# A change to a kernel

A Trainium2 kernel in Tile for eight cores. Each change is traced through the code before it is run; then its result is given, and at the end why.

## The reference

~~~python
import numpy as np
import jax
import jax.numpy as jnp
def _softmax(x, axis=-1):
    return jax.nn.softmax(x, axis=axis)
def _gelu(x):
    return jax.nn.gelu(x, approximate=True)
def _silu(x):
    return jax.nn.silu(x)
def _sigmoid(x):
    return jax.nn.sigmoid(x)
def _layernorm(x, axis=-1, eps=1e-05):
    m = jnp.mean(x, axis=axis, keepdims=True)
    v = jnp.var(x, axis=axis, keepdims=True)
    return (x - m) / jnp.sqrt(v + eps)
def _scatter_add(tgt, idx, src, axis=0):
    return tgt.at[idx].add(src)
def _segment_sum(src, seg, n):
    return jax.ops.segment_sum(src, seg, n)
kernel_name = 'mk_macaron_d1_jaxref_r8_c54fbb'
def setup_float32(seed: int=0):
    np.random.seed(seed)
    _w = jnp.asarray
    def _L0_attn_setup():
        import jax, jax.numpy as jnp
        import numpy as np
        key = jax.random.key(0)
        ks = jax.random.split(key, 5)
        B, T, D = (4, 512, 128)
        x = jax.random.normal(ks[0], (B, T, D), dtype=jnp.float32)
        Wqkv = jax.random.normal(ks[1], (D, 3 * D), dtype=jnp.float32) * D ** (-0.5)
        bqkv = jax.random.normal(ks[2], (3 * D,), dtype=jnp.float32) * 0.02
        Wout = jax.random.normal(ks[3], (D, D), dtype=jnp.float32) * D ** (-0.5)
        bout = jax.random.normal(ks[4], (D,), dtype=jnp.float32) * 0.02
        return {'x': x, 'Wqkv': Wqkv, 'bqkv': bqkv, 'Wout': Wout, 'bout': bout}
    _L0_attn_in = _L0_attn_setup()
    def _L0_ffn_setup():
        import jax, jax.numpy as jnp
        import numpy as np
        N_EMBD = 128
        NUM_EXPERTS = 8
        TOP_K = 2
        D_FF = 4 * N_EMBD
        B, S = (4, 256)
        key = jax.random.key(0)
        ks = jax.random.split(key, 7)
        scale = lambda fan_in: 1.0 / np.sqrt(fan_in)
        x = jax.random.normal(ks[0], (B, S, N_EMBD), dtype=jnp.float32)
        W_router = jax.random.normal(ks[1], (N_EMBD, NUM_EXPERTS), dtype=jnp.float32) * scale(N_EMBD)
        b_router = jnp.zeros((NUM_EXPERTS,), dtype=jnp.float32)
        W1 = jax.random.normal(ks[2], (NUM_EXPERTS, N_EMBD, D_FF), dtype=jnp.float32) * scale(N_EMBD)
        b1 = jnp.zeros((NUM_EXPERTS, D_FF), dtype=jnp.float32)
        W2 = jax.random.normal(ks[3], (NUM_EXPERTS, D_FF, N_EMBD), dtype=jnp.float32) * scale(D_FF)
        b2 = jnpp = jnp.zeros((NUM_EXPERTS, N_EMBD), dtype=jnp.float32)
        return {'x': x, 'W_router': W_router, 'b_router': b_router, 'W1': W1, 'b1': b1, 'W2': W2, 'b2': b2}
    _L0_ffn_in = _L0_ffn_setup()
    _d = {'L0_attn_x': _L0_attn_in['x'], 'L0_attn_Wqkv': _L0_attn_in['Wqkv'], 'L0_attn_bqkv': _L0_attn_in['bqkv'], 'L0_attn_Wout': _L0_attn_in['Wout'], 'L0_attn_bout': _L0_attn_in['bout'], 'L0_ffn_W_router': _L0_ffn_in['W_router'], 'L0_ffn_b_router': _L0_ffn_in['b_router'], 'L0_ffn_W1': _L0_ffn_in['W1'], 'L0_ffn_b1': _L0_ffn_in['b1'], 'L0_ffn_W2': _L0_ffn_in['W2'], 'L0_ffn_b2': _L0_ffn_in['b2']}
    _x0 = _d['L0_attn_x']
    _d['L0_attn_x'] = jax.random.normal(jax.random.fold_in(jax.random.key(0), 1), (4, 512, 128), dtype=_x0.dtype)
    del _x0
    return _d
def reference_float32(L0_attn_x, L0_attn_Wqkv, L0_attn_bqkv, L0_attn_Wout, L0_attn_bout, L0_ffn_W_router, L0_ffn_b_router, L0_ffn_W1, L0_ffn_b1, L0_ffn_W2, L0_ffn_b2):
    def _L0_attn_ref(x, Wqkv, bqkv, Wout, bout):
        import jax, jax.numpy as jnp
        import numpy as np
        qkv = jnp.einsum('btd,de->bte', x, Wqkv) + bqkv
        q, k, v = jnp.split(qkv, 3, axis=-1)
        q = q / jnp.linalg.norm(q, axis=-1, keepdims=True)
        k = k / jnp.linalg.norm(k, axis=-1, keepdims=True)
        kv = jnp.sum(k * v, axis=-2, keepdims=True)
        out = q * kv
        return jnp.einsum('btd,de->bte', out, Wout) + bout
    def _L0_ffn_ref(x, W_router, b_router, W1, b1, W2, b2):
        import jax, jax.numpy as jnp
        import numpy as np
        N_EMBD = 128
        NUM_EXPERTS = 8
        TOP_K = 2
        D_FF = 4 * N_EMBD
        B, S = (4, 256)
        Bv, Sv, D = x.shape
        flat_x = x.reshape(-1, D)
        T = flat_x.shape[0]
        logits = flat_x @ W_router + b_router
        top_vals, top_idx = jax.lax.top_k(logits, TOP_K)
        neg_inf = jnp.full_like(logits, -jnp.inf)
        sparse_logits = neg_inf.at[jnp.arange(T)[:, None], top_idx].set(top_vals)
        router_weights = jax.nn.softmax(sparse_logits, axis=-1)
        final_output = jnp.zeros_like(flat_x)
        for e in range(NUM_EXPERTS):
            expert_mask = jnp.any(top_idx == e, axis=-1)
            h = jax.nn.relu(flat_x @ W1[e] + b1[e])
            y = h @ W2[e] + b2[e]
            w = router_weights[:, e] * expert_mask.astype(x.dtype)
            final_output = final_output + y * w[:, None]
        return final_output.reshape(Bv, Sv, D)
    x = L0_attn_x
    x = x + 0.5 * _L0_ffn_ref(_layernorm(x, axis=-1), L0_ffn_W_router, L0_ffn_b_router, L0_ffn_W1, L0_ffn_b1, L0_ffn_W2, L0_ffn_b2)
    x = x + _L0_attn_ref(_layernorm(x, axis=-1), L0_attn_Wqkv, L0_attn_bqkv, L0_attn_Wout, L0_attn_bout)
    x = x + 0.5 * _L0_ffn_ref(_layernorm(x, axis=-1), L0_ffn_W_router, L0_ffn_b_router, L0_ffn_W1, L0_ffn_b1, L0_ffn_W2, L0_ffn_b2)
    return x
_drawn_inputs = setup_float32
def setup_float32(seed=0):
    import zlib
    import numpy as np
    out = dict(_drawn_inputs(seed))
    spreads = {'L0_ffn_b_router': (0.0, 0.1), 'L0_ffn_b1': (0.0, 0.1), 'L0_ffn_b2': (0.0, 0.1)}
    factors = {'L0_attn_bqkv': 2.812}
    for name, (base, spread) in spreads.items():
        noise = np.random.default_rng([zlib.crc32(name.encode()), seed]).standard_normal(out[name].shape)
        drawn = base * np.exp(spread * noise) if base else spread * noise
        out[name] = jnp.asarray(drawn.astype(out[name].dtype))
    for name, factor in factors.items():
        out[name] = (out[name] * factor).astype(out[name].dtype)
    return out
def setup_inputs():
    return {k: jnp.asarray(v).astype(jnp.bfloat16) for k, v in setup_float32(0).items()}
def reference(**inputs):
    out = reference_float32(**{k: v.astype(jnp.float32) for k, v in inputs.items()})
    return jax.tree.map(lambda v: v.astype(jnp.bfloat16), out)
~~~

## The kernel

This version passes the check below.

~~~python
from concourse import mybir, bass
from concourse.libnrt import PhysicalAddress, get_dma_mask_from_physical, logical_to_physical_core_id
from concourse.masks import make_identity
BF = mybir.dt.bfloat16
F32 = mybir.dt.float32
ET = mybir.EngineType
POOL = ET.Pool
SP = ET.SP
A = mybir.ActivationFunctionType
ALU = mybir.AluOpType
AX = mybir.AxisListType
ALL = [list(range(8))]
E, D, FF, C = 8, 128, 512, 4
RESERVE = {"H": 3, "Y": 2, "S": 1, "T": 1, "U": 1, "O": 1, "B": 1}
BIAS = (4000, 0)
PEN = (300, 500)
LN2 = 0.6931471805599453
def input_shard_spec():
    return {"L0_attn_x": ("core_a", ("core_b", "hbm"), None)}
def peer(arm, r):
    lg = arm.logical
    ph = logical_to_physical_core_id(lg - lg % 8 + r, arm.node_id_4, trn_type="TRN2")
    pa = PhysicalAddress.from_phys(ph)
    return pa.pnc, pa.rid, get_dma_mask_from_physical(arm.pa.phys, ph)
LAT = {
    "P": {"P": 0, "A": 197, "D": 197, "G": 300},
    "A": {"P": 187, "A": 150, "D": 152, "G": 160},
    "D": {"P": 181, "A": 128, "D": 127, "G": 155},
    "G": {"P": 190, "A": 150, "D": 160, "G": 96},
}
WARM_AT, THROTTLE_AT = 4990, 8400
def pe_time(cols, t):
    if t < WARM_AT:
        return cols * 0.833
    if t < THROTTLE_AT:
        return cols * 0.4167 + 2.5 * max(1, cols // 128)
    return cols * 0.516
class Plan:
    def __init__(self, pools):
        self.ops = []
        self.pools = pools
        self.users = {}
        self.base = 0
    def op(self, engs, fn, deps=(), rel=0, alloc=None, use=(), extra=0, bias=0):
        i = len(self.ops)
        deps = [d for d in deps if d is not None]
        self.ops.append(dict(engs=engs, fn=fn, deps=deps, rel=rel, alloc=alloc, use=list(use), extra=extra, bias=bias + self.base))
        for k in use:
            self.users.setdefault(k, []).append(i)
        return i
    def run(self):
        ops = self.ops
        n = len(ops)
        succ = [[] for _ in range(n)]
        for i, o in enumerate(ops):
            for d in o["deps"]:
                succ[d].append(i)
        def dur(i, e, t):
            v = ops[i]["engs"][e]
            v = v[0] if isinstance(v, tuple) else v
            return pe_time(v, t) if e == "P" else v
        def pen(i, e):
            v = ops[i]["engs"][e]
            return v[1] if isinstance(v, tuple) else 0
        bl = [0.0] * n
        for i in reversed(range(n)):
            o = ops[i]
            best = min(dur(i, e, 1e9) for e in o["engs"])
            tail = 0
            for s in succ[i]:
                lat = min(LAT[e][f] for e in o["engs"] for f in ops[s]["engs"])
                tail = max(tail, lat + bl[s])
            bl[i] = best + o["extra"] + tail
        bl = [b + o["bias"] for b, o in zip(bl, ops)]
        free = {e: 0.0 for e in "PADG"}
        done, eng, slot, start = {}, {}, {}, {}
        slots = {p: [(0.0, None)] * k for p, k in self.pools.items()}
        left = {k: len(v) for k, v in self.users.items()}
        kend = {}
        pending = set(range(n))
        order = []
        while pending:
            cand = []
            for i in pending:
                o = ops[i]
                if any(d not in done for d in o["deps"]):
                    continue
                si, st = None, 0.0
                if o["alloc"]:
                    p = o["alloc"][0]
                    fr = [(s[0], j) for j, s in enumerate(slots[p]) if s[1] is None]
                    if len(fr) < RESERVE[o["alloc"][1][0]]:
                        continue
                    st, si = min(fr)
                for e in o["engs"]:
                    r = max([o["rel"], st] + [done[d] + LAT[eng[d]][e] + ops[d]["extra"] for d in o["deps"]])
                    t = max(r, free[e])
                    cand.append((t, t + dur(i, e, t), i, e, si))
            assert cand, "no operation can run"
            best = {}
            for c in cand:
                if c[2] not in best or c[1] + pen(c[2], c[3]) < best[c[2]][1] + pen(c[2], best[c[2]][3]):
                    best[c[2]] = c
            picks = []
            for e in "PADG":
                ce = [c for c in best.values() if c[3] == e]
                if not ce:
                    continue
                m = min(c[0] for c in ce)
                top = max((c for c in ce if c[0] <= m + 250), key=lambda c: (bl[c[2]], -c[2]))
                fill = [c for c in ce if c[1] <= top[0] + 30 and c[2] != top[2]]
                if top[0] > m and fill:
                    top = max(fill, key=lambda c: (bl[c[2]], -c[2]))
                picks.append(top)
            t, f, i, e, si = min(picks, key=lambda c: (c[0], -bl[c[2]]))
            o = ops[i]
            pending.discard(i)
            start[i], done[i], eng[i], free[e] = t, f, e, f
            if o["alloc"]:
                p, k = o["alloc"]
                slots[p][si] = (0.0, k)
                slot[k] = (p, si)
            for k in o["use"]:
                left[k] -= 1
                kend[k] = max(kend.get(k, 0), f)
                if left[k] == 0:
                    p, j = slot[k]
                    slots[p][j] = (kend[k] + 187, None)
            order.append(i)
        order.sort(key=lambda i: (start[i], done[i]))
        return order, start, done, eng, slot
def kernel(tc, ins, outs):
    nc = tc.nc
    x = ins["L0_attn_x"]
    out = outs[0]
    with (
        tc.sbuf_pool(name="cst", bufs=1) as cst,
        tc.psum_pool(name="ps", bufs=1) as psp,
    ):
        cnt = [0]
        def sb(shape, dt, name):
            cnt[0] += 1
            return cst.tile(shape, dt, name=f"{name}_{cnt[0]}")
        xa = sb([128, 2, D], BF, "xa")
        xb = [xa[:, t, :] for t in range(2)]
        w1 = sb([128, E, FF], BF, "w1")
        w1p = sb([128, E, FF], BF, "w1p")
        w2 = sb([128, E, C * D], BF, "w2")
        wr = sb([128, E], BF, "wr")
        wrh = sb([128, E], BF, "wrh")
        wrl = sb([128, E], BF, "wrl")
        b2r = sb([E, D], BF, "b2r")
        boutb = sb([128, D], BF, "boutb")
        wqkv = sb([128, 3 * D], BF, "wqkv")
        wqc = sb([128, 3 * D], BF, "wqc")
        bqb = sb([128, 3 * D], BF, "bqb")
        wout = sb([128, D], BF, "wout")
        nc.scalar.preload_act_table_set("natural_log_exp_and_others")
        nc.gpsimd.dma_start(out=wr[:], in_=ins["L0_ffn_W_router"][:, :])
        nc.sync.dma_start(out=xa[:], in_=x.rearrange("t p d -> p t d"))
        for e in range(E):
            nc.sync.dma_start(out=w1[:, e, :], in_=ins["L0_ffn_W1"][e])
        for e in range(E):
            nc.sync.dma_start(out=w2[:, e], in_=ins["L0_ffn_W2"][e].rearrange("(p c) d -> p (c d)", c=C))
        nc.sync.dma_start(out=wqkv[:], in_=ins["L0_attn_Wqkv"][:, :])
        nc.sync.dma_start(out=bqb[:], in_=ins["L0_attn_bqkv"][:].unsqueeze(0).to_broadcast([128, 3 * D]))
        nc.sync.dma_start(out=wout[:], in_=ins["L0_attn_Wout"][:, :])
        nc.sync.dma_start(out=boutb[:], in_=ins["L0_attn_bout"][:].unsqueeze(0).to_broadcast([128, D]))
        ident = sb([128, 128], BF, "ident")
        make_identity(nc, ident[:])
        msub = sb([128, 128], BF, "msub")
        cen = sb([128, 128], BF, "cen")
        nc.gpsimd.affine_select(out=msub[:], in_=ident[:], compare_op=ALU.not_equal, fill=-1.0, base=-127,
                                pattern=[[0, 128]], channel_multiplier=1)
        nc.gpsimd.dma_start(out=w1p[127:128, :, :], in_=ins["L0_ffn_b1"][:, :].unsqueeze(0))
        nc.gpsimd.dma_start(out=wrh[127:128, :], in_=ins["L0_ffn_b_router"][:].unsqueeze(0))
        nc.gpsimd.tensor_scalar(cen[:], ident[:], -1.0 / 128, None, op0=ALU.add)
        nc.gpsimd.dma_start(out=b2r[:], in_=ins["L0_ffn_b2"][:, :])
        warm = sb([128, 512], BF, "warm")
        nc.vector.memset(warm[:], 0.0)
        eps = sb([128, 2], F32, "eps")
        nc.vector.memset(eps[:, 0:1], 1e-5)
        nc.vector.memset(eps[:, 1:2], -LN2)
        nc.vector.memset(wrl[:], 0.0)
        kva = [sb([128, 4], F32, "kva") for t in range(2)]
        gat = [sb([128, 8, D], BF, "gat") for t in range(2)]
        yo = [sb([128, D], BF, "yo") for t in range(2)]
        plan = Plan({"G": 7})
        op = plan.op
        where = {}
        tiles = {}
        scratch = psp.tile([128, 512], F32, name="scratch", offset=7 * 2048)
        def ps(k):
            if k not in tiles:
                bf = k[0] == "T"
                tiles[k] = psp.tile([128, 1024 if bf else 512], BF if bf else F32, name=f"ps{k}", offset=2048 * where[k][1])
            return tiles[k][:, 0:128] if k[0] in "TYOB" else tiles[k][:]
        def evac(e, dst, src):
            if e == "A":
                nc.scalar.copy(dst, src)
            else:
                nc.vector.tensor_copy(dst, src)
        def mm(o, l, r, start=True, stop=True):
            nc.tensor.matmul(o, l, r, start=start, stop=stop)
        T_W1 = [2700 + 397 * e for e in range(E)]
        T_W2 = [5980 + 397 * e for e in range(E)]
        T_QKV, T_SM = 9300, 3700
        folded = [None] * E
        keyc = [0]
        def key(p):
            keyc[0] += 1
            return f"{p}{keyc[0]}"
        def fold(e):
            k = key("H")
            m = op({"P": 512}, lambda _: mm(ps(k), msub[:], w1[:, e, :]), rel=T_W1[e], alloc=("G", k))
            folded[e] = op({"A": 478, "D": 598}, lambda g: evac(g, w1p[0:127, e, :], ps(k)[0:127, :]), [m], use=[k])
        def fold_router():
            k = key("S")
            m = op({"P": 8}, lambda _: mm(ps(k)[:, 0:E], msub[:], wr[:]), rel=T_SM, alloc=("G", k))
            a = op({"D": 73}, lambda _: nc.vector.tensor_copy(wrh[0:127, :], ps(k)[0:127, 0:E]), [m], use=[k])
            b = op({"D": 77}, lambda _: nc.vector.tensor_tensor(wrl[0:127, :], ps(k)[0:127, 0:E], wrh[0:127, :], op=ALU.subtract), [a], use=[k])
            return a, b
        def fold_qkv():
            k = key("H")
            m = op({"P": 384}, lambda _: mm(ps(k)[:, 0:384], cen[:], wqkv[:]), rel=T_QKV, alloc=("G", k))
            return op({"A": 371, "D": 465}, lambda g: evac(g, wqc[:], ps(k)[:, 0:384]), [m], use=[k])
        def transposed(src, dep, name, engs={"A": 158, "D": 131}):
            k = key("T")
            dst = sb([128, D], BF, name)
            m = op({"P": 128}, lambda _: nc.tensor.transpose(ps(k), src[:], ident[:]), dep, alloc=("G", k))
            return dst, op(engs, lambda g: evac(g, dst[:], ps(k)), [m], use=[k])
        def head(xin, dep, rel=0):
            s = {}
            st = sb([128, 6], F32, "st")
            mv = sb([128, 2], F32, "mv")
            sc = sb([128, 4], F32, "sc")
            fb = sb([128, D], BF, "fb")
            lo = sb([128, D], BF, "lo")
            a = op({"D": 202}, lambda _: nc.vector.bn_stats(st[:], xin), dep, rel=rel)
            b = op({"D": 75}, lambda _: nc.vector.bn_aggr(mv[:], st[:]), [a])
            c = op({"A": 188}, lambda _: nc.scalar.activation(sc[:, 0:1], mv[:, 1:2], A.Ln, bias=eps[:, 0:1]), [b])
            d = op({"A": 94}, lambda _: nc.scalar.activation(fb[:, 127:128], sc[:, 0:1], A.Exp, scale=0.5), [c])
            f = op({"D": 190}, lambda _: nc.vector.tensor_scalar(fb[:, 0:127], xin[:, 0:127], mv[:, 0:1], None, op0=ALU.subtract), [b])
            s["fT"], s["fTi"] = transposed(fb, [d, f], "fT")
            g = op({"A": 94}, lambda _: nc.scalar.activation(sc[:, 1:2], sc[:, 0:1], A.Exp, scale=0.5), [c])
            h = op({"A": 94}, lambda _: nc.scalar.activation(sc[:, 2:3], sc[:, 0:1], A.Exp, scale=-0.5), [c])
            h2 = op({"A": 188}, lambda _: nc.scalar.activation(sc[:, 3:4], sc[:, 0:1], A.Exp, scale=-0.5, bias=eps[:, 1:2]), [c])
            l1 = op({"D": 261}, lambda _: nc.vector.scalar_tensor_tensor(lo[:, 0:127], xin[:, 0:127], mv[:, 0:1], fb[:, 0:127], op0=ALU.subtract, op1=ALU.subtract), [f])
            l2 = op({"D": 66}, lambda _: nc.vector.tensor_tensor(lo[:, 127:128], sc[:, 1:2], fb[:, 127:128], op=ALU.subtract), [g, d])
            s["lT"], lti = transposed(lo, [l1, l2], "lT")
            k = key("S")
            fT, lT = s["fT"], s["lT"]
            def logits(_):
                q = ps(k)[:, 0:E]
                mm(q, fT[:], wrh[:], True, False)
                mm(q, fT[:], wrl[:], False, False)
                mm(q, lT[:], wrh[:], False, True)
            lg = op({"P": 120}, logits, [s["fTi"], lti, *wr_ready], alloc=("G", k))
            top = sb([128, 8], F32, "top")
            nv = sb([128, 1], F32, "nv")
            ex = sb([128, E], F32, "ex")
            mk = sb([128, E], F32, "mk")
            sm = sb([128, 1], F32, "sm")
            w = sb([128, E], F32, "w")
            wb = sb([128, E], BF, "wb")
            q1 = op({"D": 73}, lambda _: nc.vector.max(out=top[:], in_=ps(k)[:, 0:E]), [lg], use=[k])
            q2 = op({"D": 130}, lambda _: nc.vector.tensor_scalar(nv[:], top[:, 0:1], sc[:, 2:3], -1.0, op0=ALU.mult, op1=ALU.mult), [q1, h])
            q3 = op({"A": 244}, lambda _: nc.scalar.activation(ex[:], ps(k)[:, 0:E], A.Exp, bias=nv[:], scale=sc[:, 2:3]), [q2], use=[k])
            q4 = op({"D": 138}, lambda _: nc.vector.scalar_tensor_tensor(mk[:], ps(k)[:, 0:E], top[:, 1:2], ex[:], op0=ALU.is_ge, op1=ALU.mult, accum_out=sm[:]), [q3], use=[k])
            q4 = op({"D": 75}, lambda _: nc.vector.reciprocal(sm[:], sm[:]), [q4])
            q5 = op({"D": 140}, lambda _: nc.vector.tensor_scalar(w[:], mk[:], sm[:], sc[:, 3:4], op0=ALU.mult, op1=ALU.mult), [q4, h2])
            q6 = op({"D": 140}, lambda _: nc.vector.tensor_scalar(wb[:], mk[:], sm[:], 0.5, op0=ALU.mult, op1=ALU.mult), [q4], bias=-1500)
            k2 = key("T")
            wt = sb([E, D], BF, "wt")
            q7 = op({"P": 128}, lambda _: nc.tensor.transpose(ps(k2)[0:E, :], wb[:], ident[:]), [q6], alloc=("G", k2), bias=-1500)
            q8 = op({"A": 158, "D": 131}, lambda g: evac(g, wt[:], ps(k2)[0:E, :]), [q7], use=[k2], bias=-1500)
            s.update(w=w, wi=q5, wt=wt, wti=q8)
            return s
        def moe(s, xin, xdep, dst_bf, keep, dpen=0):
            fT, fTi = s["fT"], s["fTi"]
            acc = sb([128, D], F32, "acc")
            last = xdep
            for e in range(E):
                kh, ky = key("H"), key("Y")
                h = sb([128, C, 128], BF, "h")
                wv = w1p[:, e, :].rearrange("d (p c) -> d c p", c=C)
                def up(_, kh=kh, wv=wv):
                    for c in range(C):
                        mm(ps(kh)[:, c * 128:(c + 1) * 128], wv[:, c, :], fT[:])
                def relu(g, kh=kh, h=h):
                    hv = h[:].rearrange("p c t -> p (c t)")
                    if g == "A":
                        nc.scalar.activation(hv, ps(kh), A.Relu)
                    else:
                        nc.vector.tensor_scalar(hv, ps(kh), 0.0, None, op0=ALU.max)
                def down(_, ky=ky, h=h, e=e):
                    for c in range(C):
                        mm(ps(ky), h[:, c, :], w2[:, e, c * D:(c + 1) * D], c == 0, c == C - 1)
                a = op({"P": 512}, up, [fTi, folded[e]], alloc=("G", kh))
                b = op({"A": 478, "D": (598, dpen)}, relu, [a], use=[kh])
                c_ = op({"P": 512}, down, [b], rel=T_W2[e], alloc=("G", ky))
                wv_ = s["w"][:, e:e + 1]
                if e == E - 1:
                    kb = key("B")
                    bm = op({"P": 128}, lambda _, kb=kb: mm(ps(kb), s["wt"][:], b2r[:]), [s["wti"]], rel=T_SM, alloc=("G", kb))
                    last = op({"D": 202}, lambda _, kb=kb: nc.vector.tensor_tensor(acc[:], ps(kb), acc[:], op=ALU.add), [bm, last], use=[kb])
                    fin = op({"D": 263}, lambda _, ky=ky: nc.vector.scalar_tensor_tensor(dst_bf[:], ps(ky), wv_, acc[:], op0=ALU.mult, op1=ALU.add), [c_, last], use=[ky])
                    full = None
                    if keep:
                        full = op({"D": 263}, lambda _, ky=ky: nc.vector.scalar_tensor_tensor(acc[:], ps(ky), wv_, acc[:], op0=ALU.mult, op1=ALU.add), [c_, last, fin], use=[ky])
                    return acc, fin, full
                src = xin if e == 0 else acc[:]
                last = op({"D": 263}, lambda _, ky=ky, wv_=wv_, src=src: nc.vector.scalar_tensor_tensor(acc[:], ps(ky), wv_, src, op0=ALU.mult, op1=ALU.add), [c_, s["wi"], last], use=[ky])
        def attn(cc, t, x1b, acc, fin, full):
            xT, xTi = transposed(x1b, [fin], "xT")
            ku = key("U")
            m = op({"P": 384}, lambda _: mm(ps(ku)[:, 0:384], xT[:], wqc[:]), [xTi, qkv_ready], alloc=("G", ku))
            bs = sb([128, 6], F32, "bs")
            mv = sb([128, 2], F32, "mva")
            sc = sb([128, 4], F32, "sca")
            ss = sb([128, 2], F32, "ss")
            rr = sb([128, 2], F32, "rr")
            rkb = sb([128, 1], BF, "rkb")
            kb = sb([128, D], BF, "kb")
            vb = sb([128, D], BF, "vb")
            qb = sb([128, D], BF, "qb")
            jk = sb([128, D], BF, "jk")
            jq = sb([128, D], BF, "jq")
            P = sb([128, D], BF, "P")
            x1o = sb([128, D], F32, "x1o")
            a = op({"D": 202}, lambda _: nc.vector.bn_stats(bs[:], x1b[:]), [fin])
            b = op({"D": 75}, lambda _: nc.vector.bn_aggr(mv[:], bs[:]), [a])
            c = op({"A": 188}, lambda _: nc.scalar.activation(sc[:, 0:1], mv[:, 1:2], A.Ln, bias=eps[:, 0:1]), [b])
            s_ = op({"A": 94}, lambda _: nc.scalar.activation(sc[:, 1:2], sc[:, 0:1], A.Exp, scale=0.5), [c])
            ve = op({"D": 66}, lambda _: nc.vector.tensor_scalar(sc[:, 3:4], mv[:, 1:2], 1e-5, None, op0=ALU.add), [b])
            def affine(dst, j):
                return lambda _: nc.vector.scalar_tensor_tensor(dst[:], bqb[:, j * D:(j + 1) * D], sc[:, 1:2], ps(ku)[:, j * D:(j + 1) * D], op0=ALU.mult, op1=ALU.add)
            k_ = op({"D": 263}, affine(kb, 1), [m, s_], use=[ku])
            v_ = op({"D": 263}, affine(vb, 2), [m, s_], use=[ku])
            sq = op({"A": 293}, lambda _: nc.scalar.activation(jk[:], kb[:], A.Square, accum_out=ss[:, 0:1]), [k_])
            p_ = op({"D": 135}, lambda _: nc.vector.tensor_tensor(P[:], kb[:], vb[:], op=ALU.mult), [k_, v_])
            l_ = op({"A": 188}, lambda _: nc.scalar.activation(rr[:, 0:1], ss[:, 0:1], A.Ln, scale=sc[:, 3:4]), [sq, ve])
            r_ = op({"A": 94}, lambda _: nc.scalar.activation(rkb[:], rr[:, 0:1], A.Exp, scale=-0.5), [l_])
            kk = key("S")
            kv = op({"P": 60}, lambda _: mm(ps(kk)[:, 0:1], P[:], rkb[:]), [p_, r_], alloc=("G", kk))
            cp = op({"D": 65}, lambda _: nc.vector.tensor_copy(kva[t][:, 0:1], ps(kk)[:, 0:1]), [kv], use=[kk])
            xc = op({"G": 400}, lambda _: exchange(cc, t), [cp], extra=90)
            q_ = op({"D": 263}, affine(qb, 0), [m, s_], use=[ku])
            qs = op({"A": 293}, lambda _: nc.scalar.activation(jq[:], qb[:], A.Square, accum_out=ss[:, 1:2]), [q_])
            ql = op({"A": 94}, lambda _: nc.scalar.activation(rr[:, 1:2], ss[:, 1:2], A.Ln), [qs])
            qe = op({"A": 94}, lambda _: nc.scalar.activation(rr[:, 1:2], rr[:, 1:2], A.Exp, scale=-0.5), [ql])
            qT, qTi = transposed(qb, [q_], "qT")
            xo = op({"D": 202}, lambda _: nc.vector.tensor_tensor(x1o[:], acc[:], boutb[:], op=ALU.add), [full])
            kvs = sb([128, 1], F32, "kvs")
            wos = sb([128, D], BF, "wos")
            x2 = sb([128, D], F32, "x2")
            g1 = op({"D": 73}, lambda _: nc.vector.tensor_reduce(kvs[:], kva[t][:], axis=AX.X, op=ALU.add), [xc])
            g2 = op({"D": 163}, lambda _: nc.vector.tensor_scalar(wos[:], wout[:], kvs[:], None, op0=ALU.mult), [g1])
            ko = key("O")
            g3 = op({"P": 128}, lambda _: mm(ps(ko), qT[:], wos[:]), [g2, qTi], alloc=("G", ko))
            g4 = op({"D": 263}, lambda _: nc.vector.scalar_tensor_tensor(x2[:], ps(ko), rr[:, 1:2], x1o[:], op0=ALU.mult, op1=ALU.add), [g3, qe, xo], use=[ko])
            return x2, g4
        def exchange(cc, t):
            for arm in tc.SwitchCoreId([POOL], n=512):
                r = arm.logical % 8
                trs = []
                taken = 0
                for j in range(3):
                    dst = r - r % 4 + (r % 4 + j + 1) % 4
                    pid, rid, m = peer(arm, dst)
                    free = [i for i in range(16) if (m & ~taken) >> i & 1][:4]
                    mask = sum(1 << i for i in free)
                    taken |= mask
                    trs.append(bass.RemoteDMATransfer(
                        srcs=[bass.Src(kva[t][:, 0:1])],
                        dsts=[bass.Dst(kva[t][:, j + 1:j + 2], rid=rid, pnc=pid, write_sem=cc.sems[t].sem)],
                        dma_engine_mask=mask))
                cc.remote_dma_fused(trs)
            cc.wait_inc(cc.sems[t], 12, acquire=[kva[t][:, 1:4]])
        def send_out(cc, t):
            for arm in tc.SwitchCoreId([POOL, SP], n=512):
                r = arm.logical % 8
                pid, rid, m = peer(arm, 0)
                cc.remote_dma(gat[t][:, r, :], yo[t][:], remote_sem=cc.sems[2 + t], pid=pid, routing_id=rid, dma_engine_mask=m)
                if r == 0:
                    cc.wait_inc(cc.sems[2 + t], 4 * 16 + 4 * 8, acquire=[gat[t][:]])
                    for g in range(2):
                        nc.sync.dma_start(
                            out=out[2 * g + t].rearrange("(q p) d -> p q d", p=128),
                            in_=gat[t][:, 4 * g:4 * g + 4, :])
        with tc.collective(replica_groups=ALL, shared_outs=[kva[0][:, 1:4], kva[1][:, 1:4], gat[0][:], gat[1][:]], sems=4) as cc:
            wr_ready = fold_router()
            s1 = []
            for t in range(2):
                plan.base = BIAS[t]
                s1.append(head(xb[t], [], rel=2250))
            plan.base = BIAS[0]
            for e in range(E):
                fold(e)
            qkv_ready = fold_qkv()
            x2 = []
            for t in range(2):
                plan.base = BIAS[t]
                x1b = sb([128, D], BF, "x1b")
                acc, fin, full = moe(s1[t], xb[t], None, x1b, True, PEN[0])
                x2.append(attn(cc, t, x1b, acc, fin, full))
            for t in range(2):
                plan.base = BIAS[t]
                s2 = head(x2[t][0][:], [x2[t][1]])
                _, fin, _ = moe(s2, x2[t][0][:], x2[t][1], yo[t], False, PEN[1])
                op({"G": 300}, lambda _, t=t: send_out(cc, t), [fin], extra=5000)
            order, start, done, eng, slot = plan.run()
            where.update(slot)
            print("PLAN end", max(done.values()), "busy", {e: round(sum(done[i] - start[i] for i in order if eng[i] == e)) for e in "PADG"})
            for i in order:
                print("PLANROW", eng[i], round(start[i]), round(done[i] - start[i]))
            pe = [i for i in order if eng[i] == "P"]
            gap = {}
            prev = 600.0
            for i in pe:
                room = start[i] - prev
                if room > 350:
                    gap[i] = (prev, room)
                prev = done[i]
            with tc.manual_schedule(engines={ET.PE, ET.Activation, ET.DVE, ET.Pool, ET.SP}):
                for i in order:
                    if i in gap:
                        prev, room = gap[i]
                        k = int((room - 120) * (0.7 if prev > WARM_AT else 1.0) / pe_time(256, prev))
                        for _ in range(k):
                            mm(scratch[:, 0:128], warm[:, 0:128], warm[:, 0:128])
                            mm(scratch[:, 0:128], warm[:, 0:128], warm[:, 0:128])
                    plan.ops[i]["fn"](eng[i])
~~~

## The check

Each version is built for the chip and then run in the instruction-level simulator with its race detector on. The run must end, and the outputs must be finite and agree with the reference within bounds. A version can fail by a data race, a semaphore race, a deadlock, NaN or inf, wrong values, a read of memory that it has not written, or a refusal by the build. The simulator fills memory that was never written with NaN and refuses most reads of bytes that still belong to an earlier tile. Tile gives a tile its slot at its first write; tiles of one tag take their slots in the order in which the code first writes them, while other ready work may be reordered; a deadlock over slots is found when the kernel is built.

## Change 1, to the kernel above

~~~diff
--- before.py
+++ after.py
@@ -11,7 +11,7 @@
 AX = mybir.AxisListType
 ALL = [list(range(8))]
 E, D, FF, C = 8, 128, 512, 4
-RESERVE = {"H": 3, "Y": 2, "S": 1, "T": 1, "U": 1, "O": 1, "B": 1}
+RESERVE = {"H": 3, "Y": 2, "S": 1, "T": 1, "U": 1, "O": 1, "B": 1, "F": 1}
 BIAS = (4000, 0)
 PEN = (300, 500)
 LN2 = 0.6931471805599453
@@ -22,6 +22,10 @@
     ph = logical_to_physical_core_id(lg - lg % 8 + r, arm.node_id_4, trn_type="TRN2")
     pa = PhysicalAddress.from_phys(ph)
     return pa.pnc, pa.rid, get_dma_mask_from_physical(arm.pa.phys, ph)
+def quarters(m):
+    bits = [i for i in range(16) if m >> i & 1]
+    k = len(bits) // 4
+    return [sum(1 << i for i in bits[j * k:(j + 1) * k]) for j in range(4)]
 LAT = {
     "P": {"P": 0, "A": 197, "D": 197, "G": 300},
     "A": {"P": 187, "A": 150, "D": 152, "G": 160},
@@ -149,6 +153,8 @@
         wr = sb([128, E], BF, "wr")
         wrh = sb([128, E], BF, "wrh")
         wrl = sb([128, E], BF, "wrl")
+        wrf = sb([128, E], F32, "wrf")
+        brb = sb([128, E], BF, "brb")
         b2r = sb([E, D], BF, "b2r")
         boutb = sb([128, D], BF, "boutb")
         wqkv = sb([128, 3 * D], BF, "wqkv")
@@ -156,34 +162,38 @@
         bqb = sb([128, 3 * D], BF, "bqb")
         wout = sb([128, D], BF, "wout")
         nc.scalar.preload_act_table_set("natural_log_exp_and_others")
-        nc.gpsimd.dma_start(out=wr[:], in_=ins["L0_ffn_W_router"][:, :])
-        nc.sync.dma_start(out=xa[:], in_=x.rearrange("t p d -> p t d"))
-        for e in range(E):
-            nc.sync.dma_start(out=w1[:, e, :], in_=ins["L0_ffn_W1"][e])
-        for e in range(E):
-            nc.sync.dma_start(out=w2[:, e], in_=ins["L0_ffn_W2"][e].rearrange("(p c) d -> p (c d)", c=C))
+        nc.sync.dma_start(out=xa[:, 0, :], in_=x[0].rearrange("(p i) d -> i p d", i=4))
+        for lo, hi in ((0, 1), (1, 2), (2, 4), (4, 6), (6, 8)):
+            nc.sync.dma_start(out=w1[:, lo:hi, :], in_=ins["L0_ffn_W1"][lo:hi].rearrange("e d f -> d e f"))
+            if lo == 0:
+                nc.sync.dma_start(out=xa[:, 1, :], in_=x[1].rearrange("(p i) d -> i p d", i=4))
+        for lo, hi in ((0, 1), (1, 2), (2, 4), (4, 6), (6, 7), (7, 8)):
+            nc.sync.dma_start(out=w2[:, lo:hi, :], in_=ins["L0_ffn_W2"][lo:hi].rearrange("e (p c) d -> p e (c d)", c=C))
         nc.sync.dma_start(out=wqkv[:], in_=ins["L0_attn_Wqkv"][:, :])
         nc.sync.dma_start(out=bqb[:], in_=ins["L0_attn_bqkv"][:].unsqueeze(0).to_broadcast([128, 3 * D]))
         nc.sync.dma_start(out=wout[:], in_=ins["L0_attn_Wout"][:, :])
         nc.sync.dma_start(out=boutb[:], in_=ins["L0_attn_bout"][:].unsqueeze(0).to_broadcast([128, D]))
         ident = sb([128, 128], BF, "ident")
-        make_identity(nc, ident[:])
+        idf = sb([128, 128], F32, "idf")
         msub = sb([128, 128], BF, "msub")
         cen = sb([128, 128], BF, "cen")
-        nc.gpsimd.affine_select(out=msub[:], in_=ident[:], compare_op=ALU.not_equal, fill=-1.0, base=-127,
-                                pattern=[[0, 128]], channel_multiplier=1)
-        nc.gpsimd.dma_start(out=w1p[127:128, :, :], in_=ins["L0_ffn_b1"][:, :].unsqueeze(0))
-        nc.gpsimd.dma_start(out=wrh[127:128, :], in_=ins["L0_ffn_b_router"][:].unsqueeze(0))
-        nc.gpsimd.tensor_scalar(cen[:], ident[:], -1.0 / 128, None, op0=ALU.add)
-        nc.gpsimd.dma_start(out=b2r[:], in_=ins["L0_ffn_b2"][:, :])
+        with tc.manual_schedule(engines={ET.Pool}):
+            make_identity(nc, ident[:])
+            nc.gpsimd.affine_select(out=msub[:], in_=ident[:], compare_op=ALU.not_equal, fill=-1.0, base=-127,
+                                    pattern=[[0, 128]], channel_multiplier=1)
+            nc.gpsimd.dma_start(out=w1p[127:128, :, :], in_=ins["L0_ffn_b1"][:, :].unsqueeze(0))
+            nc.gpsimd.dma_start(out=wr[:], in_=ins["L0_ffn_W_router"][:, :])
+            nc.gpsimd.dma_start(out=brb[:], in_=ins["L0_ffn_b_router"][:].unsqueeze(0).to_broadcast([128, E]))
+            nc.gpsimd.dma_start(out=b2r[:], in_=ins["L0_ffn_b2"][:, :])
+            nc.gpsimd.tensor_copy(idf[:], ident[:])
         warm = sb([128, 512], BF, "warm")
         nc.vector.memset(warm[:], 0.0)
+        nc.vector.tensor_scalar(cen[:], ident[:], -1.0 / 128, None, op0=ALU.add)
         eps = sb([128, 2], F32, "eps")
         nc.vector.memset(eps[:, 0:1], 1e-5)
         nc.vector.memset(eps[:, 1:2], -LN2)
-        nc.vector.memset(wrl[:], 0.0)
         kva = [sb([128, 4], F32, "kva") for t in range(2)]
-        gat = [sb([128, 8, D], BF, "gat") for t in range(2)]
+        gat = [sb([128, 2, 4, D], BF, "gat") for t in range(2)]
         yo = [sb([128, D], BF, "yo") for t in range(2)]
         plan = Plan({"G": 7})
         op = plan.op
@@ -194,7 +204,7 @@
             if k not in tiles:
                 bf = k[0] == "T"
                 tiles[k] = psp.tile([128, 1024 if bf else 512], BF if bf else F32, name=f"ps{k}", offset=2048 * where[k][1])
-            return tiles[k][:, 0:128] if k[0] in "TYOB" else tiles[k][:]
+            return tiles[k][:, 0:128] if k[0] in "TYOBF" else tiles[k][:]
         def evac(e, dst, src):
             if e == "A":
                 nc.scalar.copy(dst, src)
@@ -202,9 +212,9 @@
                 nc.vector.tensor_copy(dst, src)
         def mm(o, l, r, start=True, stop=True):
             nc.tensor.matmul(o, l, r, start=start, stop=stop)
-        T_W1 = [2700 + 397 * e for e in range(E)]
-        T_W2 = [5980 + 397 * e for e in range(E)]
-        T_QKV, T_SM = 9300, 3700
+        T_W1 = [2700, 3100, 3850, 3850, 4600, 4600, 5350, 5350]
+        T_W2 = [5750, 6150, 6900, 6900, 7650, 7650, 8050, 8450]
+        T_QKV, T_SM = 8800, 4000
         folded = [None] * E
         keyc = [0]
         def key(p):
@@ -216,46 +226,50 @@
             folded[e] = op({"A": 478, "D": 598}, lambda g: evac(g, w1p[0:127, e, :], ps(k)[0:127, :]), [m], use=[k])
         def fold_router():
             k = key("S")
-            m = op({"P": 8}, lambda _: mm(ps(k)[:, 0:E], msub[:], wr[:]), rel=T_SM, alloc=("G", k))
-            a = op({"D": 73}, lambda _: nc.vector.tensor_copy(wrh[0:127, :], ps(k)[0:127, 0:E]), [m], use=[k])
-            b = op({"D": 77}, lambda _: nc.vector.tensor_tensor(wrl[0:127, :], ps(k)[0:127, 0:E], wrh[0:127, :], op=ALU.subtract), [a], use=[k])
-            return a, b
+            m = op({"P": 8}, lambda _: mm(ps(k)[:, 0:E], cen[:], wr[:]), rel=T_SM, alloc=("G", k))
+            a = op({"D": 73}, lambda _: nc.vector.tensor_copy(wrf[:], ps(k)[:, 0:E]), [m], use=[k])
+            b = op({"D": 73}, lambda _: nc.vector.tensor_copy(wrh[:], ps(k)[:, 0:E]), [m], use=[k])
+            c = op({"D": 77}, lambda _: nc.vector.tensor_tensor(wrl[:], ps(k)[:, 0:E], wrh[:], op=ALU.subtract), [b], use=[k])
+            return a, c
         def fold_qkv():
             k = key("H")
             m = op({"P": 384}, lambda _: mm(ps(k)[:, 0:384], cen[:], wqkv[:]), rel=T_QKV, alloc=("G", k))
             return op({"A": 371, "D": 465}, lambda g: evac(g, wqc[:], ps(k)[:, 0:384]), [m], use=[k])
-        def transposed(src, dep, name, engs={"A": 158, "D": 131}):
-            k = key("T")
-            dst = sb([128, D], BF, name)
-            m = op({"P": 128}, lambda _: nc.tensor.transpose(ps(k), src[:], ident[:]), dep, alloc=("G", k))
+        def transposed(src, dep, name, engs={"A": 158, "D": 131}, f32=False, odt=BF):
+            k = key("F" if f32 else "T")
+            dst = sb([128, D], odt, name)
+            m = op({"P": 512 if f32 else 128}, lambda _: nc.tensor.transpose(ps(k), src, (idf if f32 else ident)[:]), dep, alloc=("G", k))
             return dst, op(engs, lambda g: evac(g, dst[:], ps(k)), [m], use=[k])
-        def head(xin, dep, rel=0):
+        def head(xin, dep, rel=0, f32=False):
             s = {}
             st = sb([128, 6], F32, "st")
             mv = sb([128, 2], F32, "mv")
             sc = sb([128, 4], F32, "sc")
             fb = sb([128, D], BF, "fb")
-            lo = sb([128, D], BF, "lo")
             a = op({"D": 202}, lambda _: nc.vector.bn_stats(st[:], xin), dep, rel=rel)
             b = op({"D": 75}, lambda _: nc.vector.bn_aggr(mv[:], st[:]), [a])
             c = op({"A": 188}, lambda _: nc.scalar.activation(sc[:, 0:1], mv[:, 1:2], A.Ln, bias=eps[:, 0:1]), [b])
             d = op({"A": 94}, lambda _: nc.scalar.activation(fb[:, 127:128], sc[:, 0:1], A.Exp, scale=0.5), [c])
             f = op({"D": 190}, lambda _: nc.vector.tensor_scalar(fb[:, 0:127], xin[:, 0:127], mv[:, 0:1], None, op0=ALU.subtract), [b])
-            s["fT"], s["fTi"] = transposed(fb, [d, f], "fT")
+            s["fT"], s["fTi"] = transposed(fb[:], [d, f], "fT")
+            h = op({"A": 94}, lambda _: nc.scalar.activation(sc[:, 2:3], sc[:, 0:1], A.Exp, scale=-0.5), [c])
+            h2 = op({"G": 175}, lambda _: nc.gpsimd.tensor_scalar(sc[:, 3:4], sc[:, 2:3], 0.5, None, op0=ALU.mult), [h])
             g = op({"A": 94}, lambda _: nc.scalar.activation(sc[:, 1:2], sc[:, 0:1], A.Exp, scale=0.5), [c])
-            h = op({"A": 94}, lambda _: nc.scalar.activation(sc[:, 2:3], sc[:, 0:1], A.Exp, scale=-0.5), [c])
-            h2 = op({"A": 188}, lambda _: nc.scalar.activation(sc[:, 3:4], sc[:, 0:1], A.Exp, scale=-0.5, bias=eps[:, 1:2]), [c])
-            l1 = op({"D": 261}, lambda _: nc.vector.scalar_tensor_tensor(lo[:, 0:127], xin[:, 0:127], mv[:, 0:1], fb[:, 0:127], op0=ALU.subtract, op1=ALU.subtract), [f])
-            l2 = op({"D": 66}, lambda _: nc.vector.tensor_tensor(lo[:, 127:128], sc[:, 1:2], fb[:, 127:128], op=ALU.subtract), [g, d])
-            s["lT"], lti = transposed(lo, [l1, l2], "lT")
+            if f32:
+                rT, rTi = transposed(xin, dep, "rT", {"A": 158, "D": 198}, True, F32)
+            else:
+                r0 = op({"P": 1}, lambda _: None, dep, rel=rel)
+                rT, rTi = transposed(xin, [r0], "rT")
             k = key("S")
-            fT, lT = s["fT"], s["lT"]
             def logits(_):
                 q = ps(k)[:, 0:E]
-                mm(q, fT[:], wrh[:], True, False)
-                mm(q, fT[:], wrl[:], False, False)
-                mm(q, lT[:], wrh[:], False, True)
-            lg = op({"P": 120}, logits, [s["fTi"], lti, *wr_ready], alloc=("G", k))
+                if f32:
+                    mm(q, rT[:], wrf[:])
+                else:
+                    mm(q, rT[:], wrh[:], True, False)
+                    mm(q, rT[:], wrl[:], False, True)
+            lg = op({"P": 120}, logits, [rTi, *wr_ready], alloc=("G", k))
+            lt = sb([128, E], F32, "lt")
             top = sb([128, 8], F32, "top")
             nv = sb([128, 1], F32, "nv")
             ex = sb([128, E], F32, "ex")
@@ -263,20 +277,21 @@
             sm = sb([128, 1], F32, "sm")
             w = sb([128, E], F32, "w")
             wb = sb([128, E], BF, "wb")
-            q1 = op({"D": 73}, lambda _: nc.vector.max(out=top[:], in_=ps(k)[:, 0:E]), [lg], use=[k])
+            q0 = op({"D": 138}, lambda _: nc.vector.scalar_tensor_tensor(lt[:], brb[:], sc[:, 1:2], ps(k)[:, 0:E], op0=ALU.mult, op1=ALU.add), [lg, g], use=[k])
+            q1 = op({"D": 73}, lambda _: nc.vector.max(out=top[:], in_=lt[:]), [q0])
             q2 = op({"D": 130}, lambda _: nc.vector.tensor_scalar(nv[:], top[:, 0:1], sc[:, 2:3], -1.0, op0=ALU.mult, op1=ALU.mult), [q1, h])
-            q3 = op({"A": 244}, lambda _: nc.scalar.activation(ex[:], ps(k)[:, 0:E], A.Exp, bias=nv[:], scale=sc[:, 2:3]), [q2], use=[k])
-            q4 = op({"D": 138}, lambda _: nc.vector.scalar_tensor_tensor(mk[:], ps(k)[:, 0:E], top[:, 1:2], ex[:], op0=ALU.is_ge, op1=ALU.mult, accum_out=sm[:]), [q3], use=[k])
+            q3 = op({"A": 244}, lambda _: nc.scalar.activation(ex[:], lt[:], A.Exp, bias=nv[:], scale=sc[:, 2:3]), [q2])
+            q4 = op({"D": 138}, lambda _: nc.vector.scalar_tensor_tensor(mk[:], lt[:], top[:, 1:2], ex[:], op0=ALU.is_ge, op1=ALU.mult, accum_out=sm[:]), [q3])
             q4 = op({"D": 75}, lambda _: nc.vector.reciprocal(sm[:], sm[:]), [q4])
             q5 = op({"D": 140}, lambda _: nc.vector.tensor_scalar(w[:], mk[:], sm[:], sc[:, 3:4], op0=ALU.mult, op1=ALU.mult), [q4, h2])
-            q6 = op({"D": 140}, lambda _: nc.vector.tensor_scalar(wb[:], mk[:], sm[:], 0.5, op0=ALU.mult, op1=ALU.mult), [q4], bias=-1500)
+            q6 = op({"G": 280}, lambda _: nc.gpsimd.tensor_scalar(wb[:], mk[:], sm[:], 0.5, op0=ALU.mult, op1=ALU.mult), [q4], bias=-1500)
             k2 = key("T")
             wt = sb([E, D], BF, "wt")
             q7 = op({"P": 128}, lambda _: nc.tensor.transpose(ps(k2)[0:E, :], wb[:], ident[:]), [q6], alloc=("G", k2), bias=-1500)
             q8 = op({"A": 158, "D": 131}, lambda g: evac(g, wt[:], ps(k2)[0:E, :]), [q7], use=[k2], bias=-1500)
             s.update(w=w, wi=q5, wt=wt, wti=q8)
             return s
-        def moe(s, xin, xdep, dst_bf, keep, dpen=0):
+        def moe(s, xin, xdep, yo_, dpen=0):
             fT, fTi = s["fT"], s["fTi"]
             acc = sb([128, D], F32, "acc")
             last = xdep
@@ -304,15 +319,13 @@
                     kb = key("B")
                     bm = op({"P": 128}, lambda _, kb=kb: mm(ps(kb), s["wt"][:], b2r[:]), [s["wti"]], rel=T_SM, alloc=("G", kb))
                     last = op({"D": 202}, lambda _, kb=kb: nc.vector.tensor_tensor(acc[:], ps(kb), acc[:], op=ALU.add), [bm, last], use=[kb])
-                    fin = op({"D": 263}, lambda _, ky=ky: nc.vector.scalar_tensor_tensor(dst_bf[:], ps(ky), wv_, acc[:], op0=ALU.mult, op1=ALU.add), [c_, last], use=[ky])
-                    full = None
-                    if keep:
-                        full = op({"D": 263}, lambda _, ky=ky: nc.vector.scalar_tensor_tensor(acc[:], ps(ky), wv_, acc[:], op0=ALU.mult, op1=ALU.add), [c_, last, fin], use=[ky])
-                    return acc, fin, full
+                    dst = yo_[:] if yo_ is not None else acc[:]
+                    fin = op({"D": 263}, lambda _, ky=ky: nc.vector.scalar_tensor_tensor(dst, ps(ky), wv_, acc[:], op0=ALU.mult, op1=ALU.add), [c_, last], use=[ky])
+                    return acc, fin
                 src = xin if e == 0 else acc[:]
                 last = op({"D": 263}, lambda _, ky=ky, wv_=wv_, src=src: nc.vector.scalar_tensor_tensor(acc[:], ps(ky), wv_, src, op0=ALU.mult, op1=ALU.add), [c_, s["wi"], last], use=[ky])
-        def attn(cc, t, x1b, acc, fin, full):
-            xT, xTi = transposed(x1b, [fin], "xT")
+        def attn(cc, t, acc, fin):
+            xT, xTi = transposed(acc[:], [fin], "xT", {"A": 158, "D": 198}, True)
             ku = key("U")
             m = op({"P": 384}, lambda _: mm(ps(ku)[:, 0:384], xT[:], wqc[:]), [xTi, qkv_ready], alloc=("G", ku))
             bs = sb([128, 6], F32, "bs")
@@ -328,11 +341,11 @@
             jq = sb([128, D], BF, "jq")
             P = sb([128, D], BF, "P")
             x1o = sb([128, D], F32, "x1o")
-            a = op({"D": 202}, lambda _: nc.vector.bn_stats(bs[:], x1b[:]), [fin])
+            a = op({"D": 202}, lambda _: nc.vector.bn_stats(bs[:], acc[:]), [fin])
             b = op({"D": 75}, lambda _: nc.vector.bn_aggr(mv[:], bs[:]), [a])
             c = op({"A": 188}, lambda _: nc.scalar.activation(sc[:, 0:1], mv[:, 1:2], A.Ln, bias=eps[:, 0:1]), [b])
             s_ = op({"A": 94}, lambda _: nc.scalar.activation(sc[:, 1:2], sc[:, 0:1], A.Exp, scale=0.5), [c])
-            ve = op({"D": 66}, lambda _: nc.vector.tensor_scalar(sc[:, 3:4], mv[:, 1:2], 1e-5, None, op0=ALU.add), [b])
+            ve = op({"G": 175}, lambda _: nc.gpsimd.tensor_scalar(sc[:, 3:4], mv[:, 1:2], 1e-5, None, op0=ALU.add), [b])
             def affine(dst, j):
                 return lambda _: nc.vector.scalar_tensor_tensor(dst[:], bqb[:, j * D:(j + 1) * D], sc[:, 1:2], ps(ku)[:, j * D:(j + 1) * D], op0=ALU.mult, op1=ALU.add)
             k_ = op({"D": 263}, affine(kb, 1), [m, s_], use=[ku])
@@ -349,8 +362,8 @@
             qs = op({"A": 293}, lambda _: nc.scalar.activation(jq[:], qb[:], A.Square, accum_out=ss[:, 1:2]), [q_])
             ql = op({"A": 94}, lambda _: nc.scalar.activation(rr[:, 1:2], ss[:, 1:2], A.Ln), [qs])
             qe = op({"A": 94}, lambda _: nc.scalar.activation(rr[:, 1:2], rr[:, 1:2], A.Exp, scale=-0.5), [ql])
-            qT, qTi = transposed(qb, [q_], "qT")
-            xo = op({"D": 202}, lambda _: nc.vector.tensor_tensor(x1o[:], acc[:], boutb[:], op=ALU.add), [full])
+            qT, qTi = transposed(qb[:], [q_], "qT")
+            xo = op({"G": 381}, lambda _: nc.gpsimd.tensor_tensor(x1o[:], acc[:], boutb[:], op=ALU.add), [fin])
             kvs = sb([128, 1], F32, "kvs")
             wos = sb([128, D], BF, "wos")
             x2 = sb([128, D], F32, "x2")
@@ -381,13 +394,19 @@
             for arm in tc.SwitchCoreId([POOL, SP], n=512):
                 r = arm.logical % 8
                 pid, rid, m = peer(arm, 0)
-                cc.remote_dma(gat[t][:, r, :], yo[t][:], remote_sem=cc.sems[2 + t], pid=pid, routing_id=rid, dma_engine_mask=m)
+                q, g = r % 4, r // 4
+                cc.remote_dma_fused([
+                    bass.RemoteDMATransfer(
+                        srcs=[bass.Src(yo[t][32 * i:32 * i + 32, :])],
+                        dsts=[bass.Dst(gat[t][32 * q:32 * q + 32, g, i, :], rid=rid, pnc=pid, write_sem=cc.sems[2 + t].sem)],
+                        dma_engine_mask=mk)
+                    for i, mk in enumerate(quarters(m))])
                 if r == 0:
                     cc.wait_inc(cc.sems[2 + t], 4 * 16 + 4 * 8, acquire=[gat[t][:]])
                     for g in range(2):
                         nc.sync.dma_start(
-                            out=out[2 * g + t].rearrange("(q p) d -> p q d", p=128),
-                            in_=gat[t][:, 4 * g:4 * g + 4, :])
+                            out=out[2 * g + t].rearrange("(p i) d -> p (i d)", i=4),
+                            in_=gat[t][:, g].rearrange("p i d -> p (i d)"))
         with tc.collective(replica_groups=ALL, shared_outs=[kva[0][:, 1:4], kva[1][:, 1:4], gat[0][:], gat[1][:]], sems=4) as cc:
             wr_ready = fold_router()
             s1 = []
@@ -401,13 +420,12 @@
             x2 = []
             for t in range(2):
                 plan.base = BIAS[t]
-                x1b = sb([128, D], BF, "x1b")
-                acc, fin, full = moe(s1[t], xb[t], None, x1b, True, PEN[0])
-                x2.append(attn(cc, t, x1b, acc, fin, full))
+                acc, fin = moe(s1[t], xb[t], None, None, PEN[0])
+                x2.append(attn(cc, t, acc, fin))
             for t in range(2):
                 plan.base = BIAS[t]
-                s2 = head(x2[t][0][:], [x2[t][1]])
-                _, fin, _ = moe(s2, x2[t][0][:], x2[t][1], yo[t], False, PEN[1])
+                s2 = head(x2[t][0][:], [x2[t][1]], f32=True)
+                _, fin = moe(s2, x2[t][0][:], x2[t][1], yo[t], PEN[1])
                 op({"G": 300}, lambda _, t=t: send_out(cc, t), [fin], extra=5000)
             order, start, done, eng, slot = plan.run()
             where.update(slot)
~~~

### Trace

1. The hunks, in order.
 - `RESERVE` gains "F". `quarters(m)` splits an engine mask in four. Tiles `wrf` (F32) and `brb` (BF) are added.
 - The x load becomes two DMAs with rows permuted. W1 arrives in 5 DMAs and W2 in 6.
 - The Pool setup goes under `manual_schedule`. `idf` is new, `cen` moves to DVE, and the `wrl` memset goes.
 - `gat` becomes [128, 2, 4, D]. `ps` slices "F" keys, and the release times change.
 - `fold_router` uses `cen`. `transposed` gains an fp32 form.
 - `head` drops `lo`, transposes raw x, and adds the bias in q0. h2, q6, `ve` and `xo` move to Pool.
 - `moe` writes `acc` in place of `x1b` and `full`. `send_out` becomes a fused four-part remote DMA, and the output DMA is reshaped.

2. `quarters`: a 16-bit mask gives k=4 and four disjoint masks of 4. An 8-bit mask gives four of 2. No bits are lost when the count is 8 or 16.

3. The wait is `4 * 16 + 4 * 8` = 96. Does the count still hold? In `exchange`, three transfers of four engines meet a wait of 12, so each engine adds one. The fused send adds 4×4=16 or 4×2=8 per core, and 4·16+4·8=96. All parts name `cc.sems[2 + t].sem`, one semaphore per t. The wait is for the full total, so no partial sum can pass it.

4. Row mapping. `"(p i) d -> i p d", i=4` puts local row 4p+i at flattened position 32i+p: partition 0 is row 0, partition 33 is row 5, partition 127 is row 127. The send takes `yo[t][32*i:32*i+32]` to `gat[t][32*q + p, g, i]`. The output row is (32q+p)·4+i = 128q+4p+i, which is core q's local row 4p+i. For r=5, q=1 and g=1: yo partition 33 (i=1, p=1) goes to gat partition 33, i=1, output row 133 = 128+5. Batch 2g+t is unchanged. The eight cores write disjoint (q, g) blocks. The key/value sum does not depend on row order.

5. Is the x DMA legal? Its destination `xa[:, 0, :]` is [128, 128] and its source is [4, 32, 128]. The counts agree (16384 elements) and the row-major walk gives step 4's mapping, but the shapes differ in rank. The SBUF side keeps partitions in dim 0 alone, so the Trainium skill's rule against later dims stepping partitions is not broken. Whether `dma_start` takes unequal ranks with equal counts is not in the printed lines. This stays an open risk of refusal.

6. Weight DMAs. `w1[:, 2:4, :]` is [128, 2, 512], and the source `"e d f -> d e f"` has the same shape. W2's `p e (c d)` is [128, 2, 512], with c and d contiguous. The ranges cover 0..7 once each. Completion order is not assumed: the release times only guide the plan, and Tile tracks the reads.

7. Setup on Pool. `ident` is written before `msub` and `idf` read it, and `cen` on DVE reads `ident` across engines; Tile supplies both waits. The block closes before the later `manual_schedule`, so they do not nest. `w1p` row 127 comes from the b1 DMA and rows 0..126 from `fold`, as before.

8. Did the removed memset leave `wrl` unwritten? `tensor_tensor(wrl[:], ...)` now covers all 128 rows, and `wrh[:]` and `wrf[:]` likewise. The former row-127 DMA into `wrh` is gone, so nothing competes with the copy. `wr_ready` returns a and c; c depends on b, so all three tiles are ready.

9. Router algebra. `cen` holds 127/128 on the diagonal and -1/128 elsewhere, both exact in bf16, and it is symmetric. So x·(cen·wr) = (x-mean)·wr. q0 adds `brb` times `sc[:, 1:2]`, the standard deviation, and q3 scales by `sc[:, 2:3]`, giving rstd·(x-mean)·wr + b. Head 1 uses exact bf16 x with a hi and a lo weight; head 2 uses fp32 `rT` and `wrf`. Top-2 selection is not coarsened. `fb` keeps its std column for b1, and `msub` still folds W1.

10. Transposes. In fp32 form `src`, `idf` and the "F" PSUM tile are all F32; in bf16 form all three are BF. Callers now pass `fb[:]`, `qb[:]` or an AP, matching `src` without `[:]`. `xT` is evacuated to BF, so its matmul with `wqc` is BF on both sides. `rT` and `wrf` are both F32. An F tile sliced to 128 columns is 512 bytes, inside one bank.

11. Operands on Pool. h2 reads and writes `sc`; `ve` reads `mv`; q6 reads `mk` and `sm`; `xo` reads `acc` and `boutb`. All are SBUF, so Pool's lack of PSUM access is respected. q0 reads one PSUM tensor only. h2 has [h] and q0 has [lg, g], so the `sc` columns are written first. `sc[:, 3:4]` reaches q5 through h2.

12. `acc` in place: fin reads `ps(ky)` and `acc` and writes `acc` element by element over the same pattern. Its later readers (bn_stats, transpose, `xo`) all depend on fin, and nothing rewrites that `acc`; head 2's `moe` makes a new one. `dst` is bound once, before the return, so its lambda sees the right tile.

13. Can the new Pool work hang? Pool runs one order, identical on all cores. `exchange(cc, 0)` waits for peers whose matching send needs only earlier work. On core 0 `send_out(cc, 0)` may block Pool before the second tile's h2 or q6, but the sends it waits for stand at the same place in the other cores' order and need nothing later from core 0. No cycle forms.

14. Plan slots: "F" needs one free slot and frees at its evacuation. "S" of the logits now frees at q0, sooner than before. r0 allocates nothing and emits nothing; its P→P latency is 0 and its start precedes its successor's, so the sort keeps the order. No new holder waits on another slot.

15. Acquire and output: `acquire=[gat[t][:]]` covers the 4-D tile, and `gat[t][:, g]` flattened is [128, 512], equal to `"(p i) d -> p (i d)"` of a [512, 128] batch. SBUF growth is a few KiB at most against small totals.

16. Weighing. Counts, rows, weights and dependencies close. The riskiest new access is the fused scatter into `gat`, closed by `quarters(m)` summing to 96 and by the (p i) output view. The one open matter is the unequal rank of the x load, a possible build refusal. A pass is forecast.

Verdict before the run: it passes the check (chance of passing: 79 in 100).

### Result

The version passed the check.

## Why change 1 passed

A near version gave wrong values:

~~~text
AssertionError: relative error 2.461829e-02 > 2e-2
assert 0.024618289552656835 < 0.02
~~~

From that version to this one (the hunks that bear on the fault; 3 others are left out):

~~~diff
--- before.py
+++ after.py
@@ -154,4 +154,6 @@
         wrh = sb([128, E], BF, "wrh")
         wrl = sb([128, E], BF, "wrl")
+        wrf = sb([128, E], F32, "wrf")
+        brb = sb([128, E], BF, "brb")
         b2r = sb([E, D], BF, "b2r")
         boutb = sb([128, D], BF, "boutb")
@@ -226,18 +227,19 @@
         def fold_router():
             k = key("S")
-            m = op({"P": 8}, lambda _: mm(ps(k)[:, 0:E], msub[:], wr[:]), rel=T_SM, alloc=("G", k))
-            a = op({"D": 73}, lambda _: nc.vector.tensor_copy(wrh[0:127, :], ps(k)[0:127, 0:E]), [m], use=[k])
-            b = op({"D": 77}, lambda _: nc.vector.tensor_tensor(wrl[0:127, :], ps(k)[0:127, 0:E], wrh[0:127, :], op=ALU.subtract), [a], use=[k])
-            return a, b
+            m = op({"P": 8}, lambda _: mm(ps(k)[:, 0:E], cen[:], wr[:]), rel=T_SM, alloc=("G", k))
+            a = op({"D": 73}, lambda _: nc.vector.tensor_copy(wrf[:], ps(k)[:, 0:E]), [m], use=[k])
+            b = op({"D": 73}, lambda _: nc.vector.tensor_copy(wrh[:], ps(k)[:, 0:E]), [m], use=[k])
+            c = op({"D": 77}, lambda _: nc.vector.tensor_tensor(wrl[:], ps(k)[:, 0:E], wrh[:], op=ALU.subtract), [b], use=[k])
+            return a, c
         def fold_qkv():
             k = key("H")
             m = op({"P": 384}, lambda _: mm(ps(k)[:, 0:384], cen[:], wqkv[:]), rel=T_QKV, alloc=("G", k))
             return op({"A": 371, "D": 465}, lambda g: evac(g, wqc[:], ps(k)[:, 0:384]), [m], use=[k])
-        def transposed(src, dep, name, engs={"A": 158, "D": 131}, f32=False):
+        def transposed(src, dep, name, engs={"A": 158, "D": 131}, f32=False, odt=BF):
             k = key("F" if f32 else "T")
-            dst = sb([128, D], BF, name)
-            m = op({"P": 512 if f32 else 128}, lambda _: nc.tensor.transpose(ps(k), src[:], (idf if f32 else ident)[:]), dep, alloc=("G", k))
+            dst = sb([128, D], odt, name)
+            m = op({"P": 512 if f32 else 128}, lambda _: nc.tensor.transpose(ps(k), src, (idf if f32 else ident)[:]), dep, alloc=("G", k))
             return dst, op(engs, lambda g: evac(g, dst[:], ps(k)), [m], use=[k])
-        def head(xin, dep, rel=0):
+        def head(xin, dep, rel=0, f32=False):
             s = {}
             st = sb([128, 6], F32, "st")
@@ -250,14 +252,23 @@
             d = op({"A": 94}, lambda _: nc.scalar.activation(fb[:, 127:128], sc[:, 0:1], A.Exp, scale=0.5), [c])
             f = op({"D": 190}, lambda _: nc.vector.tensor_scalar(fb[:, 0:127], xin[:, 0:127], mv[:, 0:1], None, op0=ALU.subtract), [b])
-            s["fT"], s["fTi"] = transposed(fb, [d, f], "fT")
+            s["fT"], s["fTi"] = transposed(fb[:], [d, f], "fT")
             h = op({"A": 94}, lambda _: nc.scalar.activation(sc[:, 2:3], sc[:, 0:1], A.Exp, scale=-0.5), [c])
             h2 = op({"G": 175}, lambda _: nc.gpsimd.tensor_scalar(sc[:, 3:4], sc[:, 2:3], 0.5, None, op0=ALU.mult), [h])
+            g = op({"A": 94}, lambda _: nc.scalar.activation(sc[:, 1:2], sc[:, 0:1], A.Exp, scale=0.5), [c])
+            if f32:
+                rT, rTi = transposed(xin, dep, "rT", {"A": 158, "D": 198}, True, F32)
+            else:
+                r0 = op({"P": 1}, lambda _: None, dep, rel=rel)
+                rT, rTi = transposed(xin, [r0], "rT")
             k = key("S")
-            fT = s["fT"]
             def logits(_):
                 q = ps(k)[:, 0:E]
-                mm(q, fT[:], wrh[:], True, False)
-                mm(q, fT[:], wrl[:], False, True)
-            lg = op({"P": 120}, logits, [s["fTi"], *wr_ready], alloc=("G", k))
+                if f32:
+                    mm(q, rT[:], wrf[:])
+                else:
+                    mm(q, rT[:], wrh[:], True, False)
+                    mm(q, rT[:], wrl[:], False, True)
+            lg = op({"P": 120}, logits, [rTi, *wr_ready], alloc=("G", k))
+            lt = sb([128, E], F32, "lt")
             top = sb([128, 8], F32, "top")
             nv = sb([128, 1], F32, "nv")
@@ -267,8 +278,9 @@
             w = sb([128, E], F32, "w")
             wb = sb([128, E], BF, "wb")
-            q1 = op({"D": 73}, lambda _: nc.vector.max(out=top[:], in_=ps(k)[:, 0:E]), [lg], use=[k])
+            q0 = op({"D": 138}, lambda _: nc.vector.scalar_tensor_tensor(lt[:], brb[:], sc[:, 1:2], ps(k)[:, 0:E], op0=ALU.mult, op1=ALU.add), [lg, g], use=[k])
+            q1 = op({"D": 73}, lambda _: nc.vector.max(out=top[:], in_=lt[:]), [q0])
             q2 = op({"D": 130}, lambda _: nc.vector.tensor_scalar(nv[:], top[:, 0:1], sc[:, 2:3], -1.0, op0=ALU.mult, op1=ALU.mult), [q1, h])
-            q3 = op({"A": 244}, lambda _: nc.scalar.activation(ex[:], ps(k)[:, 0:E], A.Exp, bias=nv[:], scale=sc[:, 2:3]), [q2], use=[k])
-            q4 = op({"D": 138}, lambda _: nc.vector.scalar_tensor_tensor(mk[:], ps(k)[:, 0:E], top[:, 1:2], ex[:], op0=ALU.is_ge, op1=ALU.mult, accum_out=sm[:]), [q3], use=[k])
+            q3 = op({"A": 244}, lambda _: nc.scalar.activation(ex[:], lt[:], A.Exp, bias=nv[:], scale=sc[:, 2:3]), [q2])
+            q4 = op({"D": 138}, lambda _: nc.vector.scalar_tensor_tensor(mk[:], lt[:], top[:, 1:2], ex[:], op0=ALU.is_ge, op1=ALU.mult, accum_out=sm[:]), [q3])
             q4 = op({"D": 75}, lambda _: nc.vector.reciprocal(sm[:], sm[:]), [q4])
             q5 = op({"D": 140}, lambda _: nc.vector.tensor_scalar(w[:], mk[:], sm[:], sc[:, 3:4], op0=ALU.mult, op1=ALU.mult), [q4, h2])
@@ -413,5 +425,5 @@
             for t in range(2):
                 plan.base = BIAS[t]
-                s2 = head(x2[t][0][:], [x2[t][1]])
+                s2 = head(x2[t][0][:], [x2[t][1]], f32=True)
                 _, fin = moe(s2, x2[t][0][:], x2[t][1], yo[t], PEN[1])
                 op({"G": 300}, lambda _, t=t: send_out(cc, t), [fin], extra=5000)
~~~

The weak place is the router's precision, because top-2 selection can turn a small logit error into another expert. The starting kernel kept the low part: `mm(q, lT[:], wrh[:], False, True)` added what rounding the centred x to bf16 in `fb` had dropped.

The near version has no such term. Its logits are `mm(q, fT[:], wrh[:], True, False)` and `mm(q, fT[:], wrl[:], False, True)`: the weight has a low part, the activation does not. Its bias row is likewise multiplied only by the bf16 standard deviation in column 127. It ended in "relative error 2.461829e-02 > 2e-2". Flipped or shifted experts are the likely route; no run separates the two roundings.

This version rounds no centred x for the router. `cen` moves the mean subtraction into the weights. Head 1 transposes `xin`, already bf16, against `wrh` and `wrl`. Head 2 uses `transposed(xin, dep, "rT", {"A": 158, "D": 198}, True, F32)` and `mm(q, rT[:], wrf[:])`. q0 adds `brb[:]` times the fp32 `sc[:, 1:2]`. The code and the two runs support this much: where the result feeds a top-k, an activation rounded to bf16 needs its low part, unless, as in head 1, the input is exact in bf16 already.

On a chip. No chip run of this version is shown, and a pass in the simulator leaves that open.

The trace in hindsight. The forecast was right. Step 9 decided it: "Top-2 selection is not coarsened" holds for both heads, and the near run shows the cost of coarsening. Step 16 put the greatest risk on the scatter into `gat` instead; no printed hunk of the near diff touches that code.

Step 13 is false in "may block Pool": `cc.wait_inc` by default executes nothing and holds no engine, inside a switch arm too. Its "`exchange(cc, 0)` waits for peers" is false in the same way as to the 12: `cc.wait_inc` does not hold Pool, and the later read of `kva[t]` in g1 waits for the 12. Core 0's later accesses to `gat[t]` wait for the 96 and its Pool does not, so the absence of a cycle is easier to see than argued.

Recounted and sound: 4·16+4·8=96, row 133, the weight ranges. Step 5 rested on unseen `dma_start` behaviour; the pass settles that the build accepts the unequal ranks.

To carry over. When a change drops a low-order correction from a matmul that feeds a top-k choice, check for each operand where its rounding error is recovered: exact input, a hi/lo pair, or fp32 throughout.
